# A change to a kernel

A Trainium2 kernel in raw Bass. Each change is traced through the code before it is run; then its result is given, and at the end why.

## The inputs

From the reference program:

~~~python
kernel_name = 'mk_lm_tower_d1_tok_ids512_r4_940e83'
~~~

The reference program's inputs, by name, type and shape:

~~~text
x: int32 [2, 2048]
L0_tok_embed_table: float32 [8000, 128]
L0_tok_conv_w: float32 [128, 3]
L0_tok_gamma: float32 [128]
L0_tok_beta: float32 [128]
L0_attn_ln1_w: float32 [128]
L0_attn_ln1_b: float32 [128]
L0_attn_in_proj_w: float32 [4, 512, 128]
L0_attn_conv_w: float32 [4, 256, 4]
L0_attn_conv_b: float32 [4, 256]
L0_attn_x_proj_w: float32 [4, 40, 256]
L0_attn_dt_proj_w: float32 [4, 256, 8]
L0_attn_dt_proj_b: float32 [4, 256]
L0_attn_A_log: float32 [4, 256, 16]
L0_attn_D_param: float32 [4, 256]
L0_attn_out_proj_w: float32 [4, 128, 256]
L0_attn_block_norm_w: float32 [4, 128]
L0_attn_norm_f_w: float32 [128]
L0_attn_ln2_w: float32 [128]
L0_attn_ln2_b: float32 [128]
L0_attn_fc1_w: float32 [512, 128]
L0_attn_fc1_b: float32 [512]
L0_attn_fc2_w: float32 [128, 512]
L0_attn_fc2_b: float32 [128]
L0_ffn_Wr: float32 [128, 8]
L0_ffn_br: float32 [8]
L0_ffn_W1: float32 [8, 128, 512]
L0_ffn_b1: float32 [8, 512]
L0_ffn_W2: float32 [8, 512, 128]
L0_ffn_b2: float32 [8, 128]
~~~

## The kernel

This version passes the check below. Parts that the changes do not touch are left out, as marked.

~~~python
from contextlib import ExitStack
import concourse.bass as bass
import numpy as np
from concourse import mybir
F32 = mybir.dt.float32
BF16 = mybir.dt.bfloat16
U32 = mybir.dt.uint32
ALU = mybir.AluOpType
ACT = mybir.ActivationFunctionType
AX = mybir.AxisListType.X
ds = bass.ds
P = 128
TC = 512
BATCH = 2
TOK = 4096
NCH = TOK // TC
CPB = NCH // BATCH
TT = TC // P
NL = 4
HV = 2
NS = 16
KC = 4
KT = 3
R = 8
DI = HV * P
UN = HV * NS
ITEMS = NL * NCH
E = 8
HB = 4
EPS = 1e-5
SMALL = 2.0 ** -12
SQRT_HALF = 0.5 ** 0.5
LOG_EXP = "natural_log_exp_and_others"
VEC = {}
_at = 0
for _name, _n in (("tok_w", KT), ("tok_gamma", 1), ("tok_beta", 1), ("ln1_w", 1), ("ln1_b", 1), ("norm_f", 1),
                  ("ln2_w", 1), ("ln2_b", 1), ("fc2_b", 1), ("block_norm", NL), ("fc1_b", HB),
                  ("conv_b", NL * HV), ("dt_b", NL * HV), ("D", NL * HV), ("b1", E * HB),
                  ("A", NL * HV * NS)):
    VEC[_name] = _at
    _at += _n
NVEC = _at
CON = {}
_at = 0
for _name, _n in (("ident", P), ("mean", P), ("center", P), ("pick", 2 * NS), ("keep", ITEMS), ("eps", 1), ("one", 1),
                  ("rank", E)):
    CON[_name] = _at
    _at += _n
NCON = _at
W_TAP, W_Z, W_X, W_DT = 0, KC * DI, KC * DI + DI, KC * DI + 2 * DI
NW = W_DT + DI
ND, NP = 4, 8
NB = 4
LEAD_B, LEAD_A, LAG = 3, 3, 4
FILLS = {0: [("C", 8)], 1: [("C", 9), ("stat", 0)], 2: [("C", 10)], 3: [("C", 11)], 4: [("C", 12), ("C", 13)],
         5: [("C", 14), ("z", 0)], 6: [("C", 15), ("z", 1)], 10: [("x", 0)], 14: [("x", 1)], 17: [("xd", 0)],
         19: [("dt", 0)], 20: [("dt", 1)]}
FILLS.update({24 + n: [("C", n)] for n in range(8)})
BANK_USES = [use for slot in sorted(FILLS) for use in FILLS[slot]]
BANK_AT = {use: k for k, use in enumerate(BANK_USES)}
NBU = len(BANK_USES)
FIRST_USES = [use for use in BANK_USES if use[0] != "C" or use[1] < 8]
FIRST_AT = {use: k for k, use in enumerate(FIRST_USES)}
LAST_AT = {use: k for k, use in enumerate([use for use in BANK_USES if use[0] == "C" and use[1] >= 8])}
def rounds(eng, one_round):
    one_round(0)
    with eng.Fori(1, CPB) as k:
        one_round(k)
def later(k):
    return not isinstance(k, int) or k > 0
def lm_tower(nc, tok, embed, vec, con, win_x, win_z, conv_w, xproj, dtw, outw, fc1, fc2, wr, br, w1, w2, b2, out):
    ctx = ExitStack()
    with ctx:
        def sb(name, shape, dt=F32):
            return ctx.enter_context(nc.sbuf_tensor(name, shape, dt))
        def sem(name):
            return ctx.enter_context(nc.semaphore(name))
        psum = ctx.enter_context(nc.psum_tensor("banks", [P, 8, TC], F32))
        def bank(b):
            return psum[:, b, :]
        h0_d = nc.dram_tensor("h0_scratch", [NCH, P, TC], F32, kind="Internal").ap()
        s_d = nc.dram_tensor("s_scratch", [NCH, P, TC], F32, kind="Internal").ap()
        w_d = nc.dram_tensor("front_scratch", [NL, P, NW], F32, kind="Internal").ap()
        V = sb("V", [P, NVEC])
# ... lines 85 to 87 left out
        meanw = Cn[:, CON["mean"]:CON["mean"] + P]
        center = Cn[:, CON["center"]:CON["center"] + P]
        eps = Cn[:, CON["eps"]:CON["eps"] + 1]
        one = Cn[:, CON["one"]:CON["one"] + 1]
        def v(name, k=0):
            return V[:, VEC[name] + k:VEC[name] + k + 1]
# ... lines 94 to 97 left out
        delta = sb("delta", [P, 2, HV, TC])
        du = sb("du", [P, 2, HV, TC])
        xs = sb("xs", [P, 2, HV, TC])
        zs = sb("zs", [P, 2, HV, TC])
# ... lines 102 to 105 left out
        hn = sb("hn", [P, KC - 1 + TC])
        h_init = sb("h_init", [P, HV, NS])
        sq = sb("sq", [P, TC])
        lnv = sb("lnv", [P, TC])
        rstd = sb("rstd", [P, TC])
        xd = sb("xd", [P, TC])
        rest = sb("rest", [96, TC])
        mid = sb("mid", [96, TC], BF16)
        ea = sb("ea", [P, HV, TC])
        pos = sb("pos", [P, HV, TC])
        w1p = sb("w1p", [P, HV, TC])
        lg = sb("lg", [P, HV, TC])
        small = sb("small", [P, HV, TC])
        small_pos = sb("small_pos", [P, HV, TC])
# ... lines 120 to 132 left out
        r_ready = sem("r_ready")
# ... lines 134 to 169 left out
                def one_round(k):
                    for s in range(2):
                        sp.wait_ge(q0["h0_made"][s], k + 1)
                        sp.dma_start(h0_d[k + s * CPB, :, :], s_h0[s])\
                          .then_inc(q0["h0_kept"][s], 16)
                        sp.wait_ge(q0["scl"][s], 3 * k + 2)
                        sp.dma_start(s_d[k + s * CPB, :, :], s_s[s])\
                          .then_inc(q0["s_kept"][s], 16)
# ... lines 178 to 199 left out
                def one_round(k):
                    for s in range(2):
                        pe.wait_ge(gathered[s], (k + 1) * 16 * TT)
                        for t in range(TT):
                            last = pe.transpose(bank(4 * s)[:, t * P:(t + 1) * P], g_tok[:, s, t * P:(t + 1) * P], ident)
                        last.then_inc(q0["turned"][s], 1)
                    for m, (src, ready, count) in enumerate(((ta, "tap2", k + 1), (s_h0, "h0_made", k + 1),
                                                             (s_s, "scl", 3 * k + 2)), 1):
                        for s in range(2):
                            pe.wait_ge(q0[ready][s], count)
                            pe.matmul(bank(4 * s + 1), center, src[s], start=True, stop=True)\
                              .then_inc(q0["cen"][s], 1)
                        for s in range(2):
                            pe.wait_ge(q0["sqd"][s], 3 * k + m)
                            pe.matmul(bank(4 * s + 2), meanw, s_sq[s], start=True, stop=True)\
                              .then_inc(q0["var"][s], 1)
# ... lines 216 to 299 left out
        squared = sem("squared")
        logged = sem("logged")
        rstd_in = sem("rstd_in")
        hist_in = sem("hist_in")
        hn_in = sem("hn_in")
        z_raw = sem("z_raw")
        xs_in = sem("xs_in")
        xd_in = sem("xd_in")
        part_in = sem("part_in")
        stack_in = sem("stack_in")
        abs_in = sem("abs_in")
        exp_in = sem("exp_in")
        plus_in = sem("plus_in")
        ln_in = sem("ln_in")
        half_sq = sem("half_sq")
        small_in = sem("small_in")
        err_in = sem("err_in")
        base_in = sem("base_in")
        soft = sem("soft")
        delta_in = sem("delta_in")
        du_in = sem("du_in")
        bank_full = sem("bank_full")
        bank_free = sem("bank_free")
# ... lines 323 to 331 left out
        yz_in = sem("yz_in")
        o_full = sem("o_full")
        def col(t, k):
            return t[:, ds(k, 1)] if not isinstance(k, int) else t[:, k:k + 1]
        def par(t, i, h):
            return t[:, i % 2, h, :]
        def par2(t, i):
            return t[:, i % 2, :, :]
        def chunk(i):
            return r[:, i % NCH, :]
        def place(i, use):
            if isinstance(i, int) and i in (-1, ITEMS - 1):
                return (FIRST_AT if i < 0 else LAST_AT)[use]
            return BANK_AT[use]
        def fill(i, use):
            if isinstance(i, int) and i < 0:
                return place(i, use)
            return NBU * i + len(FIRST_USES) + place(i, use)
        def shared(i, use):
            return bank(6 + place(i, use) % 2)
        Y, BB = (0, 1), (2, 3, 4, 5)
        with nc.Block() as block:
# ... lines 354 to 375 left out
            def _(pe):
                def take(i, use):
                    f = fill(i, use)
                    if not isinstance(f, int) or f >= 2:
                        pe.wait_ge(bank_free, f - 1)
                def bring(i, u):
                    g = UN * i + u
                    h, n = (u % UN) // NS, u % NS
                    ii = i + u // UN
                    if u % UN == 0:
                        pe.wait_ge(stack_in, ii + 1)
                    if not isinstance(g, int) or g >= NB:
                        pe.wait_ge(scanned, g - NB + 1)
                    pe.matmul(bank(BB[u % NB]), pick[:, n, :], par_s(ii), start=True, stop=True).then_inc(b_full, 1)
                def par_s(i):
                    return stack[:, i % 2, :]
                def bring_c(i, j, n, use):
                    take(i, use)
                    if n == 0:
                        pe.wait_ge(stack_in, j + 1)
                    pe.matmul(shared(i, use), pick[:, NS + n, :], par_s(j), start=True, stop=True)\
                      .then_inc(bank_full, 1)
                def add_up(i, u):
                    g, h, n = UN * i + u, u // NS, u % NS
                    if n == 0 and h == 0 and (not isinstance(i, int) or i > 0):
                        pe.wait_ge(yt_in, 2 * i - 1)
                    if n == 0 and h == 1 and (not isinstance(i, int) or i > 0):
                        pe.wait_ge(r_ready, NCH + i)
                    pe.wait_ge(prod_in, g + 1)
                    pe.matmul(bank(Y[h]), ident, prod[:, u % NP, :], start=(n == 0), stop=(n == NS - 1)).then_inc(prod_used, 1)
                def project(i):
                    pe.wait_ge(yz_in, 2 * i + 2)
                    pe.wait_ge(out_in, 16 * (i + 1))
                    for h in range(HV):
                        mm = pe.matmul(bank(Y[1]), wo[:, h, :], yz[:, h, :], start=(h == 0), stop=(h == HV - 1))
                    mm.then_inc(o_full, 1)
                def front(i, step):
                    j = i + 1
                    what, h = step[0], step[1]
                    if what == "stat":
                        take(i, ("stat", 0))
                        pe.wait_ge(squared, j + 1)
                        pe.matmul(shared(i, ("stat", 0)), meanw, sq[:, :], start=True, stop=True).then_inc(bank_full, 1)
                    elif what == "z":
                        take(i, ("z", h))
                        if h == 0:
                            pe.wait_ge(hn_in, j + 1)
                            pe.wait_ge(front_in, 16 * (j + 1))
                        pe.matmul(shared(i, ("z", h)), wf[:, W_Z + h * P:W_Z + h * P + P], hn[:, KC - 1:KC - 1 + TC],
                                  start=True, stop=True).then_inc(bank_full, 1)
                    elif what == "x":
                        k = step[2]
                        if k == 0:
                            take(i, ("x", h))
                        o = W_TAP + k * DI + h * P
                        mm = pe.matmul(shared(i, ("x", h)), wf[:, o:o + P], hn[:, k:k + TC],
                                       start=(k == 0), stop=(k == KC - 1))
                        if k == KC - 1:
                            mm.then_inc(bank_full, 1)
                    elif what == "xd":
                        if h == 0:
                            take(i, ("xd", 0))
                            pe.wait_ge(xs_in, 2 * j + 2)
                        mm = pe.matmul(shared(i, ("xd", 0)), wf[:, W_X + h * P:W_X + h * P + P], par(xs, j, h),
                                       start=(h == 0), stop=(h == HV - 1))
                        if h == HV - 1:
                            mm.then_inc(bank_full, 1)
                    elif what == "dt":
                        take(i, ("dt", h))
                        if h == 0:
                            pe.wait_ge(xd_in, j + 1)
                        pe.matmul(shared(i, ("dt", h)), wf[:, W_DT + h * P:W_DT + h * P + P], xd[:, :],
                                  start=True, stop=True).then_inc(bank_full, 1)
                FRONT = {1: [("stat", 0)], 5: [("z", 0)], 6: [("z", 1)], 16: [("xd", 0)], 17: [("xd", 1)],
                         19: [("dt", 0)], 20: [("dt", 1)]}
                FRONT.update({7 + 4 * h + k: [("x", h, k)] for h in range(HV) for k in range(KC)})
                def body(i, first, last):
                    for u in range(UN):
                        w = u - LAG
                        if w >= 0:
                            add_up(i, w)
                        elif not first:
                            add_up(i - 1, w + UN)
                        if u + LEAD_B < UN or not last:
                            bring(i, u + LEAD_B)
                        for use in FILLS.get(u, []):
                            if use[0] == "C" and (use[1] >= 8 or not last):
                                bring_c(i, i if use[1] >= 8 else i + 1, use[1], use)
                        if u == 7 and not first:
                            project(i - 1)
                        if not last:
                            for step in FRONT.get(u, []):
                                front(i, step)
                for slot in sorted(FRONT):
                    for step in FRONT[slot]:
                        front(-1, step)
                for n in range(8):
                    bring_c(-1, 0, n, ("C", n))
                for u in range(LEAD_B):
                    bring(0, u)
                body(0, True, False)
                with pe.Fori(1, ITEMS - 1) as i:
# ... lines 478 to 483 left out
            def _(act):
                def decays(i, u):
                    g, h, n = UN * i + u, (u % UN) // NS, u % NS
                    ii = i + u // UN
                    if u % UN == 0:
                        act.wait_ge(delta_in, ii + 1)
                    if not isinstance(g, int) or g >= ND:
                        act.wait_ge(scanned, g - ND + 1)
                    act.activation(decay[:, u % ND, :], par(delta, ii, h), ACT.Exp,
                                   scale=col(V, VEC["A"] + (ii // NCH) * UN + h * NS + n)).then_inc(decay_in, 1)
                def copy_c(i, j, n, use):
                    act.wait_ge(bank_full, fill(i, use) + 1)
                    if not isinstance(j, int) or j > 0:
                        act.wait_ge(prod_in, UN * (j - 1) + NS + n + 1)
                    act.activation(c_all[:, n, :], shared(i, use), ACT.Copy).then_inc(c_in, 1)
                    act.wait_ge(c_in, NS * j + n + 1)
                    act.sem_inc(bank_free, 1)
                def front(i, step):
                    j = i + 1
                    l = j // NCH
                    if step == "square":
                        act.wait_ge(r_ready, j + 1)
                        act.activation(sq[:, :], chunk(j), ACT.Square).then_inc(squared, 1)
                    elif step == "rstd":
                        act.wait_ge(bank_full, fill(i, ("stat", 0)) + 1)
                        act.activation(lnv[:, :], shared(i, ("stat", 0)), ACT.Ln, bias=eps).then_inc(bank_free, 1)
                        act.wait_ge(bank_free, fill(i, ("stat", 0)) + 1)
                        act.activation(rstd[:, :], lnv[:, :], ACT.Exp, scale=-0.5).then_inc(rstd_in, 1)
                    elif step in ("z0", "z1"):
                        h = int(step[1])
                        act.wait_ge(bank_full, fill(i, ("z", h)) + 1)
                        act.activation(ea[:, h, :], shared(i, ("z", h)), ACT.Copy).then_inc(bank_free, 1)
                    elif step == "silu":
                        if not isinstance(j, int) or j > 1:
                            act.wait_ge(yz_in, 2 * j - 2)
                        for h in range(HV):
                            act.wait_ge(bank_full, fill(i, ("x", h)) + 1)
                            act.activation(par(xs, j, h), shared(i, ("x", h)), ACT.Silu,
                                           bias=col(V, VEC["conv_b"] + l * HV + h)).then_inc(xs_in, 1)
                            act.wait_ge(xs_in, 2 * j + h + 1)
                            act.sem_inc(bank_free, 1)
                        act.activation(par2(zs, j), ea[:, :, :], ACT.Silu).then_inc(z_raw, 1)
                        act.preload_act_table_set(LOG_EXP)
                    elif step == "xd":
                        act.wait_ge(bank_full, fill(i, ("xd", 0)) + 1)
                        act.activation(xd[:, :], shared(i, ("xd", 0)), ACT.Copy).then_inc(xd_in, 1)
                        act.wait_ge(xd_in, j + 1)
                        act.sem_inc(bank_free, 1)
                    elif step in ("dt0", "dt1"):
                        h = int(step[2])
                        act.wait_ge(bank_full, fill(i, ("dt", h)) + 1)
                        if h == 0:
                            act.wait_ge(z_raw, j + 1)
                        dtb = col(V, VEC["dt_b"] + l * HV + h)
                        act.activation(ea[:, h, :], shared(i, ("dt", h)), ACT.Abs, bias=dtb).then_inc(abs_in, 1)
                        act.activation(pos[:, h, :], shared(i, ("dt", h)), ACT.Relu, bias=dtb).then_inc(bank_free, 1)
                    elif step == "exp":
                        act.wait_ge(abs_in, 2 * j + 2)
                        act.activation(ea[:, :, :], ea[:, :, :], ACT.Exp, scale=-1.0).then_inc(exp_in, 1)
                        act.wait_ge(exp_in, j + 1)
                        if not isinstance(j, int) or j > 0:
                            act.wait_ge(delta_in, j)
                        act.activation(small[:, :, :], ea[:, :, :], ACT.Square, scale=SQRT_HALF).then_inc(half_sq, 1)
                    elif step == "ln":
                        act.wait_ge(plus_in, j + 1)
                        act.activation(lg[:, :, :], w1p[:, :, :], ACT.Ln).then_inc(ln_in, 1)
                FRONT = {0: ["square"], 2: ["rstd"], 6: ["z0"], 7: ["z1"], 15: ["silu"], 18: ["xd"], 20: ["dt0"],
                         21: ["dt1"], 22: ["exp"], 24: ["ln"]}
                def body(i, first, last):
                    for u in range(UN):
                        if u + LEAD_A < UN or not last:
                            decays(i, u + LEAD_A)
                        if u == 0 and not first:
                            copy_c(i - 1, i, 7, ("C", 7))
                        for use in FILLS.get(u - 1, []):
                            if use[0] == "C" and (use[1] >= 8 or not last):
                                copy_c(i, i if use[1] >= 8 else i + 1, use[1], use)
                            elif use == ("stat", 0) and not last:
                                front(i, "rstd")
                            elif use[0] == "z" and not last:
                                front(i, "z%d" % use[1])
                        if not last:
                            for step in FRONT.get(u, []):
                                if step not in ("rstd", "z0", "z1"):
                                    front(i, step)
                act.preload_act_table_set(LOG_EXP)
                for slot in sorted(FRONT):
                    for step in FRONT[slot]:
                        front(-1, step)
                for n in range(8):
                    copy_c(-1, 0, n, ("C", n))
                for u in range(LEAD_A):
                    decays(0, u)
                body(0, True, False)
                with act.Fori(1, ITEMS - 1) as i:
# ... lines 579 to 581 left out
            def _(dve):
                def drive(i, u):
                    g, h = UN * i + u, (u % UN) // NS
                    ii = i + u // UN
                    if u % UN == 0:
                        dve.wait_ge(du_in, ii + 1)
                    dve.wait_ge(b_full, g + 1)
                    dve.tensor_tensor(bank(BB[u % NB]), par(du, ii, h), bank(BB[u % NB]), ALU.mult).then_inc(drive_in, 1)
                def scan(i, u, keeps):
                    g, h, n = UN * i + u, u // NS, u % NS
                    dve.wait_ge(decay_in, g + 1)
                    dve.wait_ge(drive_in, g + 1)
                    if not isinstance(g, int) or g >= NS:
                        dve.wait_ge(prod_in, g - NS + 1)
                    if n == 0 and (not isinstance(g, int) or g > 0):
                        dve.wait_ge(kept, 2 * i + h if h == 0 or keeps else 2 * i)
                    dve.tensor_tensor_scan(h_ring[:, n, :], decay[:, u % ND, :], bank(BB[u % NB]),
                                           h_init[:, h, n:n + 1], ALU.mult, ALU.add).then_inc(scanned, 1)
                def keep(i, h):
                    j = i + 1
                    dve.wait_ge(scanned, UN * i + NS * (h + 1))
                    dve.tensor_scalar(h_init[:, h, :], h_ring[:, :, TC - 1:TC].rearrange("p n a -> p (n a)"),
                                      col(Cn, CON["keep"] + j), None, ALU.mult).then_inc(kept, 1)
                def gate(i, h):
                    dve.wait_ge(prod_used, UN * i + NS * (h + 1))
                    dve.scalar_tensor_tensor(yt[:, :], par(xs, i, h), col(V, VEC["D"] + (i // NCH) * HV + h),
                                             bank(Y[h]), ALU.mult, ALU.add).then_inc(yt_in, 1)
                    dve.wait_ge(yt_in, 2 * i + h + 1)
                    if h == 0 and (not isinstance(i, int) or i > 0):
                        dve.wait_ge(o_full, i)
                    dve.tensor_tensor(yz[:, h, :], yt[:, :], par(zs, i, h), ALU.mult).then_inc(yz_in, 1)
                def residual(i):
                    dve.wait_ge(o_full, i + 1)
                    dve.tensor_tensor(chunk(i), chunk(i), bank(Y[1]), ALU.add).then_inc(r_ready, 1)
                def front(i, step):
                    j = i + 1
                    l = j // NCH
                    if step == "hn":
                        if not isinstance(j, int) or j > 0:
                            dve.wait_ge(bank_full, fill(i - 1, ("x", 1)) + 1)
                        dve.tensor_scalar(hn[:, 0:KC - 1], hn[:, TC:TC + KC - 1], col(Cn, CON["keep"] + j), None,
                                          ALU.mult).then_inc(hist_in, 1)
                        dve.wait_ge(hist_in, j + 1)
                        dve.wait_ge(rstd_in, j + 1)
                        dve.scalar_tensor_tensor(hn[:, KC - 1:KC - 1 + TC], chunk(j), col(V, VEC["block_norm"] + l),
                                                 rstd[:, :], ALU.mult, ALU.mult).then_inc(hn_in, 1)
                    elif step == "hi":
                        dve.wait_ge(xd_in, j + 1)
                        dve.tensor_copy(par_s(j, 0, 96), xd[0:96, :]).then_inc(part_in, 1)
                    elif step == "rest":
                        dve.wait_ge(part_in, 3 * j + 1)
                        dve.tensor_tensor(rest[:, :], xd[0:96, :], par_s(j, 0, 96), ALU.subtract).then_inc(part_in, 1)
                    elif step == "mid":
                        dve.wait_ge(part_in, 3 * j + 2)
                        dve.tensor_copy(mid[:, :], rest[:, :]).then_inc(part_in, 1)
                    elif step == "lo":
                        dve.wait_ge(part_in, 3 * j + 3)
                        dve.tensor_copy(par_s(j, 32, 64), mid[32:64, :])
                        dve.tensor_tensor(par_s(j, 64, 96), rest[64:96, :], mid[64:96, :], ALU.subtract)\
                           .then_inc(stack_in, 1)
                    elif step == "plus":
                        dve.wait_ge(exp_in, j + 1)
                        dve.tensor_scalar(w1p[:, :, :], ea[:, :, :], 1.0, None, ALU.add).then_inc(plus_in, 1)
                    elif step == "err":
                        dve.wait_ge(ln_in, j + 1)
                        dve.scalar_tensor_tensor(w1p[:, :, :], w1p[:, :, :], -1.0, ea[:, :, :], ALU.add, ALU.subtract)\
                           .then_inc(err_in, 1)
                    elif step == "diff":
                        dve.wait_ge(base_in, j + 1)
                        dve.tensor_tensor(lg[:, :, :], lg[:, :, :], w1p[:, :, :], ALU.subtract).then_inc(soft, 1)
                    elif step == "choose":
                        dve.wait_ge(soft, 2 * j + 1)
                        dve.scalar_tensor_tensor(lg[:, :, :], ea[:, :, :], SMALL, lg[:, :, :], ALU.is_ge, ALU.mult)\
                           .then_inc(soft, 1)
                    elif step == "delta":
                        dve.wait_ge(soft, 2 * j + 2)
                        dve.tensor_tensor(par2(delta, j), lg[:, :, :], small_pos[:, :, :], ALU.add).then_inc(delta_in, 1)
                    elif step == "du":
                        dve.wait_ge(delta_in, j + 1)
                        dve.tensor_tensor(par2(du, j), par2(delta, j), par2(xs, j), ALU.mult).then_inc(du_in, 1)
                def par_s(i, a, b):
                    return stack[a:b, i % 2, :]
                FRONT = {4: ["hn"], 18: ["hi"], 19: ["rest"], 20: ["mid"], 21: ["lo"], 23: ["plus"], 24: ["err"],
                         26: ["diff"], 27: ["choose"], 28: ["delta"], 29: ["du"]}
                def body(i, first, last):
                    for u in range(UN):
                        if u + 1 < UN or not last:
                            drive(i, u + 1)
                        if u == 0 and not first:
                            keep(i - 1, 1)
                        if u == NS and not last:
                            keep(i, 0)
                        scan(i, u, not last)
                        if u == 5 and not first:
                            gate(i - 1, 1)
                        if u == 9 and not first:
                            residual(i - 1)
                        if u == 22:
                            gate(i, 0)
                        if not last:
                            for step in FRONT.get(u, []):
                                front(i, step)
                for slot in sorted(FRONT):
                    for step in FRONT[slot]:
                        front(-1, step)
                drive(0, 0)
                body(0, True, False)
                with dve.Fori(1, ITEMS - 1) as i:
# ... lines 690 to 694 left out
            def _(pool):
                def weigh(i, u):
                    g, h, n = UN * i + u, u // NS, u % NS
                    if h == 0:
                        pool.wait_ge(c_in, NS * i + n + 1)
                    pool.wait_ge(scanned, g + 1)
                    if not isinstance(g, int) or g >= NP:
                        pool.wait_ge(prod_used, g - NP + 1)
                    pool.tensor_tensor(prod[:, u % NP, :], h_ring[:, n, :], c_all[:, n, :], ALU.mult).then_inc(prod_in, 1)
                def front(i, step):
                    j = i + 1
                    if step == "small":
                        pool.wait_ge(half_sq, j + 1)
                        pool.tensor_tensor(small[:, :, :], ea[:, :, :], small[:, :, :], ALU.subtract)\
                            .then_inc(small_in, 1)
                    elif step == "small_pos":
                        pool.wait_ge(small_in, j + 1)
                        pool.tensor_tensor(small_pos[:, :, :], small[:, :, :], pos[:, :, :], ALU.add)
                    elif step == "base":
                        pool.wait_ge(err_in, j + 1)
                        pool.tensor_tensor(w1p[:, :, :], w1p[:, :, :], small[:, :, :], ALU.add).then_inc(base_in, 1)
                FRONT = {22: ["small"], 23: ["small_pos"], 24: ["base"]}
                def body(i, last):
                    for u in range(UN):
                        weigh(i, u)
                        if not last:
                            for step in FRONT.get(u, []):
                                front(i, step)
                for slot in sorted(FRONT):
                    for step in FRONT[slot]:
                        front(-1, step)
                body(0, False)
                with pool.Fori(1, ITEMS - 1) as i:
                    body(i, False)
# ... lines 729 to 731 left out
def tail(nc, ctx, sem, bank, v, V, Cn, r, ident, meanw, center, eps, h0_d, s_d, fc1, fc2, wr, br, w1, w2, b2, out,
# ... lines 733 to 746 left out
    D = [delta[:, s, :, :] for s in range(2)]
# ... lines 748 to 762 left out
    lg = [route[:, s, 0] for s in range(2)]
# ... lines 764 to 767 left out
    def chunk_d(t, k, s):
        return t[k + s * CPB, :, :]
    def chunk(k, s):
        return r[:, k + s * CPB, :]
# ... lines 772 to 781 left out
            def one_round(k):
                for s in range(2):
                    if later(k):
                        sp.wait_ge(q["a1"][s], k)
                    if later(k):
                        sp.wait_ge(q["h1"][s], k)
                    sp.dma_start(s_in[s], chunk_d(s_d, k, s)).then_inc(q["s_in"][s], 16)
                    sp.dma_start(h0_in[s], chunk_d(h0_d, k, s)).then_inc(q["h0_in"][s], 16)
                for s in range(2):
                    sp.wait_ge(q["res"][s], k + 1)
                    sp.dma_start(out[k + s * CPB, :, :, :].rearrange("t p c -> p t c"),
                                 acc[s].rearrange("p (t c) -> p t c", t=TT)).then_inc(q["out_kept"][s], 16)
# ... lines 794 to 886 left out
                def square(m, s):
                    act.wait_ge(q["cen"][s], 2 * k + m)
                    act.activation(sqb[s], bank(4 * s + 1), ACT.Square).then_inc(q["sqd"][s], 1)
# ... lines 890 to 930 left out
                def each(f):
                    for s in range(2):
                        f(s)
# ... lines 934 to 941 left out
                def scaled(m, dst):
                    def f(s):
                        dve.wait_ge(q["rst"][s], 3 * k + m + 1)
                        dve.tensor_tensor(dst[s], bank(4 * s + 1), rsb[s], ALU.mult).then_inc(q["scl"][s], 1)
                    return f
# ... lines 947 to 995 left out
def kernel(**inputs):
# ... lines 997 to 999 left out
    def cols(x):
        return x.reshape(-1, P).T
# ... lines 1002 to 1039 left out
    args = [nc.dram_tensor(k, x.shape, mybir.dt.from_np(x.dtype), kind="ExternalInput").ap() for k, x in arrays.items()]
    args.append(nc.dram_tensor("out_0", (NCH, TT, P, P), F32, kind="ExternalOutput").ap())
# ... lines 1042 to 1045 left out
~~~

## The check

Each version is built for the chip and then run in the instruction-level simulator with its race detector on. The run must end, and the outputs must be finite and agree with the reference within bounds. A version can fail by a data race, a semaphore race, a deadlock, NaN or inf, wrong values, a read of memory that it has not written, or a refusal by the build. The simulator fills memory that was never written with NaN and refuses most reads of bytes that still belong to an earlier tile. The race detector takes semaphore waits and drains, with what follows from them, as order. Queue order serves between TensorE's matmuls and transposes, except in the row-tile case below; on another engine it does not order a compute instruction's write after an earlier compute instruction's read, whatever the distance. It also counts as data races, when nothing orders them, two engines on one PSUM bank and 32-partition quadrant, reads included; two matmuls from different row tiles of one tiling mode into one bank and quadrant; and two Pool instructions in which different Q7 cores both read or both write the same 16 partitions, the cores being counted from each operand's start partition. A wait on an engine's compute instruction covers its earlier compute instructions. Most reads of SBUF or PSUM bytes last written under another tensor's name are refused, padding included.

## Change 1, to the kernel above

~~~diff
--- before.py
+++ after.py
@@ -52,16 +52,18 @@
 ND, NP = 4, 8
 NB = 4
 LEAD_B, LEAD_A, LAG = 3, 3, 4
-FILLS = {0: [("C", 8)], 1: [("C", 9), ("stat", 0)], 2: [("C", 10)], 3: [("C", 11)], 4: [("C", 12), ("C", 13)],
-         5: [("C", 14), ("z", 0)], 6: [("C", 15), ("z", 1)], 10: [("x", 0)], 14: [("x", 1)], 17: [("xd", 0)],
-         19: [("dt", 0)], 20: [("dt", 1)]}
-FILLS.update({24 + n: [("C", n)] for n in range(8)})
+CF = 11
+FILLS = {0: [("C", 11), ("C", 12)], 1: [("C", 13)], 2: [("C", 14)], 3: [("C", 15)], 6: [("z", 0)], 7: [("z", 1)],
+         10: [("x", 0)], 13: [("x", 1)], 16: [("xd", 0)], 18: [("dt", 0)], 25: [("dt", 1)], 28: [("stat", 0)]}
+for _n in range(CF):
+    FILLS.setdefault(21 + _n, []).append(("C", _n))
 BANK_USES = [use for slot in sorted(FILLS) for use in FILLS[slot]]
 BANK_AT = {use: k for k, use in enumerate(BANK_USES)}
 NBU = len(BANK_USES)
-FIRST_USES = [use for use in BANK_USES if use[0] != "C" or use[1] < 8]
+FIRST_USES = ([("stat", -1)] + [(what, h) for what, h in BANK_USES if what in ("z", "x", "xd", "dt")]
+              + [("C", n) for n in range(CF)] + [("stat", 0)])
 FIRST_AT = {use: k for k, use in enumerate(FIRST_USES)}
-LAST_AT = {use: k for k, use in enumerate([use for use in BANK_USES if use[0] == "C" and use[1] >= 8])}
+LAST_AT = {use: k for k, use in enumerate([use for use in BANK_USES if use[0] == "C" and use[1] >= CF])}
 def rounds(eng, one_round):
     one_round(0)
     with eng.Fori(1, CPB) as k:
@@ -302,7 +304,7 @@
         rstd_in = sem("rstd_in")
         hist_in = sem("hist_in")
         hn_in = sem("hn_in")
-        z_raw = sem("z_raw")
+        z_in = sem("z_in")
         xs_in = sem("xs_in")
         xd_in = sem("xd_in")
         part_in = sem("part_in")
@@ -315,7 +317,8 @@
         small_in = sem("small_in")
         err_in = sem("err_in")
         base_in = sem("base_in")
-        soft = sem("soft")
+        diff_in = sem("diff_in")
+        chosen = sem("chosen")
         delta_in = sem("delta_in")
         du_in = sem("du_in")
         bank_full = sem("bank_full")
@@ -413,9 +416,9 @@
                     j = i + 1
                     what, h = step[0], step[1]
                     if what == "stat":
-                        take(i, ("stat", 0))
-                        pe.wait_ge(squared, j + 1)
-                        pe.matmul(shared(i, ("stat", 0)), meanw, sq[:, :], start=True, stop=True).then_inc(bank_full, 1)
+                        take(i, step)
+                        pe.wait_ge(squared, j + h + 2)
+                        pe.matmul(shared(i, step), meanw, sq[:, :], start=True, stop=True).then_inc(bank_full, 1)
                     elif what == "z":
                         take(i, ("z", h))
                         if h == 0:
@@ -446,9 +449,11 @@
                             pe.wait_ge(xd_in, j + 1)
                         pe.matmul(shared(i, ("dt", h)), wf[:, W_DT + h * P:W_DT + h * P + P], xd[:, :],
                                   start=True, stop=True).then_inc(bank_full, 1)
-                FRONT = {1: [("stat", 0)], 5: [("z", 0)], 6: [("z", 1)], 16: [("xd", 0)], 17: [("xd", 1)],
-                         19: [("dt", 0)], 20: [("dt", 1)]}
-                FRONT.update({7 + 4 * h + k: [("x", h, k)] for h in range(HV) for k in range(KC)})
+                FRONT = {6: [("z", 0)], 7: [("z", 1)], 15: [("xd", 0)], 16: [("xd", 1)], 18: [("dt", 0)],
+                         25: [("dt", 1)], 28: [("stat", 0)]}
+                for h in range(HV):
+                    for k, slot in enumerate((8, 9, 10, 10)):
+                        FRONT.setdefault(slot + 3 * h, []).append(("x", h, k))
                 def body(i, first, last):
                     for u in range(UN):
                         w = u - LAG
@@ -458,19 +463,22 @@
                             add_up(i - 1, w + UN)
                         if u + LEAD_B < UN or not last:
                             bring(i, u + LEAD_B)
-                        for use in FILLS.get(u, []):
-                            if use[0] == "C" and (use[1] >= 8 or not last):
-                                bring_c(i, i if use[1] >= 8 else i + 1, use[1], use)
-                        if u == 7 and not first:
-                            project(i - 1)
                         if not last:
                             for step in FRONT.get(u, []):
                                 front(i, step)
+                        for use in FILLS.get(u, []):
+                            if use[0] == "C" and (use[1] >= CF or not last):
+                                bring_c(i, i if use[1] >= CF else i + 1, use[1], use)
+                        if u == 12 and not first:
+                            project(i - 1)
+                front(-1, ("stat", -1))
                 for slot in sorted(FRONT):
                     for step in FRONT[slot]:
-                        front(-1, step)
-                for n in range(8):
+                        if step[0] != "stat":
+                            front(-1, step)
+                for n in range(CF):
                     bring_c(-1, 0, n, ("C", n))
+                front(-1, ("stat", 0))
                 for u in range(LEAD_B):
                     bring(0, u)
                 body(0, True, False)
@@ -485,8 +493,8 @@
                 def decays(i, u):
                     g, h, n = UN * i + u, (u % UN) // NS, u % NS
                     ii = i + u // UN
-                    if u % UN == 0:
-                        act.wait_ge(delta_in, ii + 1)
+                    if n == 0:
+                        act.wait_ge(delta_in, HV * ii + h + 1)
                     if not isinstance(g, int) or g >= ND:
                         act.wait_ge(scanned, g - ND + 1)
                     act.activation(decay[:, u % ND, :], par(delta, ii, h), ACT.Exp,
@@ -499,79 +507,85 @@
                     act.wait_ge(c_in, NS * j + n + 1)
                     act.sem_inc(bank_free, 1)
                 def front(i, step):
+                    what, h = step
                     j = i + 1
                     l = j // NCH
-                    if step == "square":
-                        act.wait_ge(r_ready, j + 1)
-                        act.activation(sq[:, :], chunk(j), ACT.Square).then_inc(squared, 1)
-                    elif step == "rstd":
-                        act.wait_ge(bank_full, fill(i, ("stat", 0)) + 1)
-                        act.activation(lnv[:, :], shared(i, ("stat", 0)), ACT.Ln, bias=eps).then_inc(bank_free, 1)
-                        act.wait_ge(bank_free, fill(i, ("stat", 0)) + 1)
+                    if what == "square":
+                        act.wait_ge(r_ready, j + h + 2)
+                        act.activation(sq[:, :], chunk(j + h + 1), ACT.Square).then_inc(squared, 1)
+                    elif what == "stat":
+                        act.wait_ge(bank_full, fill(i, step) + 1)
+                        act.activation(lnv[:, :], shared(i, step), ACT.Ln, bias=eps).then_inc(bank_free, 1)
+                        act.wait_ge(bank_free, fill(i, step) + 1)
                         act.activation(rstd[:, :], lnv[:, :], ACT.Exp, scale=-0.5).then_inc(rstd_in, 1)
-                    elif step in ("z0", "z1"):
-                        h = int(step[1])
+                    elif what == "z":
+                        if h == 0 and (not isinstance(j, int) or j > 1):
+                            act.wait_ge(yz_in, 2 * j - 2)
                         act.wait_ge(bank_full, fill(i, ("z", h)) + 1)
-                        act.activation(ea[:, h, :], shared(i, ("z", h)), ACT.Copy).then_inc(bank_free, 1)
-                    elif step == "silu":
-                        if not isinstance(j, int) or j > 1:
-                            act.wait_ge(yz_in, 2 * j - 2)
+                        act.activation(par(zs, j, h), shared(i, ("z", h)), ACT.Copy).then_inc(bank_free, 1)
+                    elif what == "silu":
                         for h in range(HV):
                             act.wait_ge(bank_full, fill(i, ("x", h)) + 1)
                             act.activation(par(xs, j, h), shared(i, ("x", h)), ACT.Silu,
                                            bias=col(V, VEC["conv_b"] + l * HV + h)).then_inc(xs_in, 1)
                             act.wait_ge(xs_in, 2 * j + h + 1)
                             act.sem_inc(bank_free, 1)
-                        act.activation(par2(zs, j), ea[:, :, :], ACT.Silu).then_inc(z_raw, 1)
+                        act.activation(par2(zs, j), par2(zs, j), ACT.Silu).then_inc(z_in, 1)
                         act.preload_act_table_set(LOG_EXP)
-                    elif step == "xd":
+                    elif what == "xd":
                         act.wait_ge(bank_full, fill(i, ("xd", 0)) + 1)
                         act.activation(xd[:, :], shared(i, ("xd", 0)), ACT.Copy).then_inc(xd_in, 1)
                         act.wait_ge(xd_in, j + 1)
                         act.sem_inc(bank_free, 1)
-                    elif step in ("dt0", "dt1"):
-                        h = int(step[2])
+                    elif what == "dt":
                         act.wait_ge(bank_full, fill(i, ("dt", h)) + 1)
-                        if h == 0:
-                            act.wait_ge(z_raw, j + 1)
+                        if not isinstance(j, int) or j > 0:
+                            act.wait_ge(delta_in, HV * (j - 1) + h + 1)
                         dtb = col(V, VEC["dt_b"] + l * HV + h)
                         act.activation(ea[:, h, :], shared(i, ("dt", h)), ACT.Abs, bias=dtb).then_inc(abs_in, 1)
                         act.activation(pos[:, h, :], shared(i, ("dt", h)), ACT.Relu, bias=dtb).then_inc(bank_free, 1)
-                    elif step == "exp":
-                        act.wait_ge(abs_in, 2 * j + 2)
-                        act.activation(ea[:, :, :], ea[:, :, :], ACT.Exp, scale=-1.0).then_inc(exp_in, 1)
-                        act.wait_ge(exp_in, j + 1)
-                        if not isinstance(j, int) or j > 0:
-                            act.wait_ge(delta_in, j)
-                        act.activation(small[:, :, :], ea[:, :, :], ACT.Square, scale=SQRT_HALF).then_inc(half_sq, 1)
-                    elif step == "ln":
-                        act.wait_ge(plus_in, j + 1)
-                        act.activation(lg[:, :, :], w1p[:, :, :], ACT.Ln).then_inc(ln_in, 1)
-                FRONT = {0: ["square"], 2: ["rstd"], 6: ["z0"], 7: ["z1"], 15: ["silu"], 18: ["xd"], 20: ["dt0"],
-                         21: ["dt1"], 22: ["exp"], 24: ["ln"]}
+                    elif what == "exp":
+                        act.wait_ge(abs_in, HV * j + h + 1)
+                        act.activation(ea[:, h, :], ea[:, h, :], ACT.Exp, scale=-1.0).then_inc(exp_in, 1)
+                        act.wait_ge(exp_in, HV * j + h + 1)
+                        act.activation(small[:, h, :], ea[:, h, :], ACT.Square, scale=SQRT_HALF).then_inc(half_sq, 1)
+                    elif what == "ln":
+                        act.wait_ge(plus_in, HV * j + h + 1)
+                        act.activation(lg[:, h, :], w1p[:, h, :], ACT.Ln).then_inc(ln_in, 1)
+                FRONT = {14: [("silu", 0)], 17: [("xd", 0)], 19: [("dt", 0)], 20: [("exp", 0)], 22: [("ln", 0)],
+                         26: [("dt", 1)], 27: [("exp", 1), ("square", 0)], 29: [("ln", 1)]}
                 def body(i, first, last):
                     for u in range(UN):
                         if u + LEAD_A < UN or not last:
                             decays(i, u + LEAD_A)
                         if u == 0 and not first:
-                            copy_c(i - 1, i, 7, ("C", 7))
+                            copy_c(i - 1, i, CF - 1, ("C", CF - 1))
                         for use in FILLS.get(u - 1, []):
-                            if use[0] == "C" and (use[1] >= 8 or not last):
-                                copy_c(i, i if use[1] >= 8 else i + 1, use[1], use)
-                            elif use == ("stat", 0) and not last:
-                                front(i, "rstd")
-                            elif use[0] == "z" and not last:
-                                front(i, "z%d" % use[1])
+                            if use[0] == "C" and (use[1] >= CF or not last):
+                                copy_c(i, i if use[1] >= CF else i + 1, use[1], use)
+                            elif use[0] in ("stat", "z", "dt") and use != ("dt", 0) and not last:
+                                front(i, use)
                         if not last:
                             for step in FRONT.get(u, []):
-                                if step not in ("rstd", "z0", "z1"):
+                                if step != ("dt", 1):
                                     front(i, step)
                 act.preload_act_table_set(LOG_EXP)
-                for slot in sorted(FRONT):
-                    for step in FRONT[slot]:
-                        front(-1, step)
-                for n in range(8):
+                front(-1, ("square", -1))
+                front(-1, ("stat", -1))
+                for h in range(HV):
+                    front(-1, ("z", h))
+                front(-1, ("silu", 0))
+                front(-1, ("xd", 0))
+                for h in range(HV):
+                    front(-1, ("dt", h))
+                for h in range(HV):
+                    front(-1, ("exp", h))
+                for h in range(HV):
+                    front(-1, ("ln", h))
+                front(-1, ("square", 0))
+                for n in range(CF):
                     copy_c(-1, 0, n, ("C", n))
+                front(-1, ("stat", 0))
                 for u in range(LEAD_A):
                     decays(0, u)
                 body(0, True, False)
@@ -583,8 +597,8 @@
                 def drive(i, u):
                     g, h = UN * i + u, (u % UN) // NS
                     ii = i + u // UN
-                    if u % UN == 0:
-                        dve.wait_ge(du_in, ii + 1)
+                    if u % NS == 0:
+                        dve.wait_ge(du_in, HV * ii + h + 1)
                     dve.wait_ge(b_full, g + 1)
                     dve.tensor_tensor(bank(BB[u % NB]), par(du, ii, h), bank(BB[u % NB]), ALU.mult).then_inc(drive_in, 1)
                 def scan(i, u, keeps):
@@ -613,7 +627,7 @@
                 def residual(i):
                     dve.wait_ge(o_full, i + 1)
                     dve.tensor_tensor(chunk(i), chunk(i), bank(Y[1]), ALU.add).then_inc(r_ready, 1)
-                def front(i, step):
+                def front(i, step, h=0):
                     j = i + 1
                     l = j // NCH
                     if step == "hn":
@@ -640,29 +654,32 @@
                         dve.tensor_tensor(par_s(j, 64, 96), rest[64:96, :], mid[64:96, :], ALU.subtract)\
                            .then_inc(stack_in, 1)
                     elif step == "plus":
-                        dve.wait_ge(exp_in, j + 1)
-                        dve.tensor_scalar(w1p[:, :, :], ea[:, :, :], 1.0, None, ALU.add).then_inc(plus_in, 1)
+                        dve.wait_ge(exp_in, HV * j + h + 1)
+                        dve.tensor_scalar(w1p[:, h, :], ea[:, h, :], 1.0, None, ALU.add).then_inc(plus_in, 1)
                     elif step == "err":
-                        dve.wait_ge(ln_in, j + 1)
-                        dve.scalar_tensor_tensor(w1p[:, :, :], w1p[:, :, :], -1.0, ea[:, :, :], ALU.add, ALU.subtract)\
+                        dve.wait_ge(ln_in, HV * j + h + 1)
+                        dve.scalar_tensor_tensor(w1p[:, h, :], w1p[:, h, :], -1.0, ea[:, h, :], ALU.add, ALU.subtract)\
                            .then_inc(err_in, 1)
                     elif step == "diff":
-                        dve.wait_ge(base_in, j + 1)
-                        dve.tensor_tensor(lg[:, :, :], lg[:, :, :], w1p[:, :, :], ALU.subtract).then_inc(soft, 1)
+                        dve.wait_ge(base_in, HV * j + h + 1)
+                        dve.tensor_tensor(lg[:, h, :], lg[:, h, :], w1p[:, h, :], ALU.subtract).then_inc(diff_in, 1)
                     elif step == "choose":
-                        dve.wait_ge(soft, 2 * j + 1)
-                        dve.scalar_tensor_tensor(lg[:, :, :], ea[:, :, :], SMALL, lg[:, :, :], ALU.is_ge, ALU.mult)\
-                           .then_inc(soft, 1)
+                        dve.wait_ge(diff_in, HV * j + h + 1)
+                        dve.scalar_tensor_tensor(lg[:, h, :], ea[:, h, :], SMALL, lg[:, h, :], ALU.is_ge, ALU.mult)\
+                           .then_inc(chosen, 1)
                     elif step == "delta":
-                        dve.wait_ge(soft, 2 * j + 2)
-                        dve.tensor_tensor(par2(delta, j), lg[:, :, :], small_pos[:, :, :], ALU.add).then_inc(delta_in, 1)
+                        dve.wait_ge(chosen, HV * j + h + 1)
+                        dve.tensor_tensor(par(delta, j, h), lg[:, h, :], small_pos[:, h, :], ALU.add)\
+                           .then_inc(delta_in, 1)
                     elif step == "du":
-                        dve.wait_ge(delta_in, j + 1)
-                        dve.tensor_tensor(par2(du, j), par2(delta, j), par2(xs, j), ALU.mult).then_inc(du_in, 1)
+                        dve.wait_ge(delta_in, HV * j + h + 1)
+                        dve.tensor_tensor(par(du, j, h), par(delta, j, h), par(xs, j, h), ALU.mult).then_inc(du_in, 1)
                 def par_s(i, a, b):
                     return stack[a:b, i % 2, :]
-                FRONT = {4: ["hn"], 18: ["hi"], 19: ["rest"], 20: ["mid"], 21: ["lo"], 23: ["plus"], 24: ["err"],
-                         26: ["diff"], 27: ["choose"], 28: ["delta"], 29: ["du"]}
+                FRONT = {1: [("hn", 0)], 18: [("hi", 0)], 19: [("rest", 0)], 20: [("mid", 0)],
+                         21: [("lo", 0), ("plus", 0)], 23: [("err", 0)], 25: [("diff", 0)], 26: [("choose", 0)],
+                         27: [("delta", 0)], 28: [("du", 0), ("plus", 1)], 30: [("err", 1)]}
+                LATE = {2: "diff", 3: "choose", 4: "delta", 5: "du"}
                 def body(i, first, last):
                     for u in range(UN):
                         if u + 1 < UN or not last:
@@ -672,18 +689,22 @@
                         if u == NS and not last:
                             keep(i, 0)
                         scan(i, u, not last)
-                        if u == 5 and not first:
+                        if u in LATE and not first:
+                            front(i - 1, LATE[u], 1)
+                        if u == 6 and not first:
                             gate(i - 1, 1)
-                        if u == 9 and not first:
+                        if u == 14 and not first:
                             residual(i - 1)
                         if u == 22:
                             gate(i, 0)
                         if not last:
-                            for step in FRONT.get(u, []):
-                                front(i, step)
+                            for step, h in FRONT.get(u, []):
+                                front(i, step, h)
                 for slot in sorted(FRONT):
-                    for step in FRONT[slot]:
-                        front(-1, step)
+                    for step, h in FRONT[slot]:
+                        front(-1, step, h)
+                for step in LATE.values():
+                    front(-1, step, 1)
                 drive(0, 0)
                 body(0, True, False)
                 with dve.Fori(1, ITEMS - 1) as i:
@@ -701,28 +722,27 @@
                     if not isinstance(g, int) or g >= NP:
                         pool.wait_ge(prod_used, g - NP + 1)
                     pool.tensor_tensor(prod[:, u % NP, :], h_ring[:, n, :], c_all[:, n, :], ALU.mult).then_inc(prod_in, 1)
-                def front(i, step):
+                def front(i, step, h):
                     j = i + 1
                     if step == "small":
-                        pool.wait_ge(half_sq, j + 1)
-                        pool.tensor_tensor(small[:, :, :], ea[:, :, :], small[:, :, :], ALU.subtract)\
+                        pool.wait_ge(half_sq, HV * j + h + 1)
+                        pool.tensor_tensor(small[:, h, :], ea[:, h, :], small[:, h, :], ALU.subtract)\
                             .then_inc(small_in, 1)
                     elif step == "small_pos":
-                        pool.wait_ge(small_in, j + 1)
-                        pool.tensor_tensor(small_pos[:, :, :], small[:, :, :], pos[:, :, :], ALU.add)
+                        pool.wait_ge(small_in, HV * j + h + 1)
+                        pool.tensor_tensor(small_pos[:, h, :], small[:, h, :], pos[:, h, :], ALU.add)
                     elif step == "base":
-                        pool.wait_ge(err_in, j + 1)
-                        pool.tensor_tensor(w1p[:, :, :], w1p[:, :, :], small[:, :, :], ALU.add).then_inc(base_in, 1)
-                FRONT = {22: ["small"], 23: ["small_pos"], 24: ["base"]}
+                        pool.wait_ge(err_in, HV * j + h + 1)
+                        pool.tensor_tensor(w1p[:, h, :], w1p[:, h, :], small[:, h, :], ALU.add).then_inc(base_in, 1)
+                FRONT = {21: ("small", 0), 22: ("small_pos", 0), 23: ("base", 0), 28: ("small", 1),
+                         29: ("small_pos", 1), 30: ("base", 1)}
                 def body(i, last):
                     for u in range(UN):
                         weigh(i, u)
-                        if not last:
-                            for step in FRONT.get(u, []):
-                                front(i, step)
+                        if not last and u in FRONT:
+                            front(i, *FRONT[u])
                 for slot in sorted(FRONT):
-                    for step in FRONT[slot]:
-                        front(-1, step)
+                    front(-1, *FRONT[slot])
                 body(0, False)
                 with pool.Fori(1, ITEMS - 1) as i:
                     body(i, False)
~~~

### Trace

1. The hunks, in order.
   - FILLS, FIRST_USES and LAST_AT are rebuilt around `CF = 11` (banks 6 and 7).
   - `z_raw` becomes `z_in`, and `soft` is split into `diff_in` and `chosen`.
   - PE: `stat` takes an item offset h. The FRONT slots move, front runs before `bring_c`, and `project` moves to u==12.
   - ACT: `decays` waits per half. `square`/`stat` run one item ahead, z is copied to `zs`, and dt/exp/ln run per half on `ea`, `pos`, `small`, `lg`.
   - DVE: `drive` and plus..du run per half. LATE runs half 1 in the next body, `hn` moves to slot 1, and gate and residual move to 6 and 14.
   - Pool: small, small_pos and base run per half.

2. Bank table. By slot the uses are C11 0, C12 1, C13 2, C14 3, C15 4, z0 5, z1 6, x0 7, x1 8, xd 9, dt0 10, C0..C3 11-14, dt1 15, C4 16, C5 17, C6 18, stat 19, C7..C10 20-23, so NBU=24. FIRST_USES is 1+7+11+1=20. Both are even, so `bank(6 + place % 2)` agrees with the parity of `fill`. The last item gives C11..C15 = 0..4, equal to BANK_AT. C10 of body 30 has fill 24*30+20+23=763, and C11 of body 31 has 764: contiguous.

3. Does PE fill in this order? x0 has k=0..3 at slots 8,9,10,10 and x1 at 11,12,13,13; xd is at 15 and 16, dt0 at 18. No C use falls between 8 and 18. At 25 front puts dt1 before C4, and at 28 stat before C7, as in the table. The prologue runs stat -1, z0, z1, x0, x1, xd, dt0, dt1, C0..C10, stat 0, the same as FIRST_USES.

4. Does ACT release in this order? Slot 0 copies C10. Slots 1-4 copy C11..C15, 7 and 8 take z0 and z1, 14 x0/x1, 17 xd, 19 dt0, 22-25 C0..C3, 26 dt1 then C4, 27 C5, 28 C6, 29 stat then C7, 30 C8, 31 C9. `use != ("dt", 0)` and `if step != ("dt", 1)` prevent doubles. Each `sem_inc(bank_free, 1)` follows a wait on its own activation (`c_in`, `xs_in`, `xd_in`), so it cannot overtake an attached increment. No semaphore race arises here.

5. Stat ahead. Prologue h=-1: `r_ready` >= 1, chunk(0), squared=1, and PE waits 0-1+2=1. h=0: chunk(1), PE waits 2. Body 0 does chunk(2) with wait 3. Body 6 takes chunk(8%8=0) at `r_ready` >= 9, which is NCH+1, so residual(0) is in. Body 30 computes an item 32 at `r_ready` >= 33; its value is finite and unread, since `hn` is skipped when last. PE's wait is 31+0+2=33, met by ACT's 33rd square.

6. Could that early stat overwrite `rstd` or `lnv` while in use? `hn` of item i+1 sits in body i slot 1 and waits `rstd_in` >= i+2. PE z waits `hn_in`, and ACT z waits that bank at slot 7. Slot 29's Ln and Exp come after, so both the DVE read of `rstd` and the Exp read of `lnv` are covered. The same chain holds in the prologue. `sq`: ACT waited on the stat's `bank_full` before the next square.

7. `hn` at slot 1: `dve.wait_ge(bank_full, fill(i - 1, ("x", 1)) + 1)` covers the old z and x matmuls; `hist_in` covers its own history read. `rstd_in` follows the square, which follows `r_ready` for that chunk.

8. z into `zs`. Item j-2 shares the slot; `act.wait_ge(yz_in, 2 * j - 2)` now stands before z0, ahead of both the zs and the later xs writes. For j=2 it needs 2, gate(0,1). In body i that is gate(i-1,1) at DVE 6, needing add_up(i-1,31) at PE slot 3; ACT reaches the wait at slot 7, having issued decays through 10. No circle. The in-place Silu reads copies made on the same queue, where issue order is not enough. The `xs_in` wait directly above it is on a later ACT instruction and covers both copies.

9. With `z_raw` gone, who protects `ea`? Nothing puts z there now. dt half h waits `delta_in` >= 2(j-1)+h+1. delta(j-1,h) stands behind `chosen`, `diff_in` and `base_in`; base follows small and small_pos on Pool. This releases `ea`, `pos`, `small`, `small_pos` and `lg` of that half. `z_in` has no waiter; gate's read of `zs` is behind later ACT increments such as `exp_in`.

10. Half counters: exp, plus, ln, err, base, diff, chosen, delta and du each fire (j,0) then (j,1), giving 2j+1 and 2j+2. LATE calls `front(i - 1, ..., 1)`, j=i, before half 0 of i+1 at 25-28: monotone. Body 31 still runs LATE, since it is gated only by `not first`. plus half 1 at DVE 28 overwrites `w1p`; its diff read at slot 2 is behind choose's `diff_in` wait. small_pos has no increment, yet delta is behind `base_in`, a later Pool instruction.

11. First use of half 1: `decays(i,16)` at ACT slot 13 wants `delta_in` 2i+2, given at DVE 4. `drive(i,16)` at DVE 15 wants `du_in` 2i+2, given at 5. Half 0 of i+1: decays at ACT 29 wants delta from DVE 27, and drive at DVE 31 wants du from 28. In the prologue all LATE steps precede `drive(0,0)`.

12. Deadlock walk for half 0: ACT exp 20, Pool small 21, DVE plus 21, ACT ln 22, DVE err 23, Pool base 23, DVE diff 25. ACT 22 copies C0 first; PE C0 at 21 needs `stack_in` from DVE 21, whose scan needs decays from ACT 18. Half 1: PE dt1 25, ACT 26, exp 27, DVE plus 28, ACT ln 29, DVE err 30, Pool base 30, DVE diff next slot 2. All run forward. Prologue ln1 waits plus1, behind du0, base0, err0 and ln0: resolved.

13. Does a tight take stall? C12 at PE slot 0 needs C10 copied at ACT slot 0, after decays(3) waiting on scan(i-1,31). DVE 31 needs PE brings only from slots up to 29. C7 at PE 28 needs C6 at ACT 28, needing PE 27, Pool weigh 22 and scan 27. C15 at ACT 4 needs weigh(i-1,31), behind Pool base at 30, behind DVE err at 30. Each is met.

14. Bank 1: project at PE 12 waits `yz_in` 2i (DVE 6); residual at DVE 14 waits `o_full` i; add_up(i,16) at PE 20 waits `r_ready` NCH+i. gate(i,0) at 22 still has `o_full` i. Ordered throughout.

15. c_all: copying C_n of i+1 waits `prod_in` 32i+16+n+1; ACT asks at slot 22+n (21+n for C12..C15, counted on from body i), Pool delivers at 16+n. `c_in` still rises in n order. The new operands are slices of existing SBUF tiles from partition 0, with GpSimd kept off PSUM.

16. The SP weight reloads and the PE/ACT/DVE ends of the loop are left out; no verdict is drawn from them.

17. Weighing: no failure follows from printed lines. The riskiest new access is ACT's z copy into `zs`, closed by the moved `yz_in` wait and, for the in-place Silu, by `act.wait_ge(xs_in, 2 * j + h + 1)`. The forecast is that the version passes.

Verdict before the run: it passes the check (chance of passing: 87 in 100).

### Result

The version passed the check.

## Why change 1 passed

A near version deadlocked:

~~~text
DeadlockException: Deadlock detected!
simulate(): machine quiescent with 10 timeline(s) still parked — deadlock:
  Core 0: DVE waits for PE, PE waits for ACT, ACT waits for DVE.
  The program has branches, so an instruction said to be still to come may never run.
  Core 0: DVE is stuck at I-2865 (TensorTensor, kernel.py:601): b_full (Sem166) is 39 and must be >= 40. PE I-928 (Matmult, kernel.py:392) adds 1 on each pass of its loop, and PE is stuck in that loop at I-984; 60 more instructions would add to it.
[cut]
~~~

From that version to this one (the hunks that bear on the fault; 3 others are left out):

~~~diff
--- before.py
+++ after.py
@@ -54,6 +54,6 @@
 LEAD_B, LEAD_A, LAG = 3, 3, 4
 CF = 11
-FILLS = {0: [("C", 11), ("C", 12)], 1: [("C", 13)], 2: [("z", 0), ("C", 14)], 3: [("z", 1), ("C", 15)],
-         7: [("x", 0)], 11: [("x", 1)], 15: [("xd", 0)], 17: [("dt", 0)], 25: [("dt", 1)], 28: [("stat", 0)]}
+FILLS = {0: [("C", 11), ("C", 12)], 1: [("C", 13)], 2: [("C", 14)], 3: [("C", 15)], 6: [("z", 0)], 7: [("z", 1)],
+         10: [("x", 0)], 13: [("x", 1)], 16: [("xd", 0)], 18: [("dt", 0)], 25: [("dt", 1)], 28: [("stat", 0)]}
 for _n in range(CF):
     FILLS.setdefault(21 + _n, []).append(("C", _n))
@@ -450,7 +450,9 @@
                         pe.matmul(shared(i, ("dt", h)), wf[:, W_DT + h * P:W_DT + h * P + P], xd[:, :],
                                   start=True, stop=True).then_inc(bank_full, 1)
-                FRONT = {2: [("z", 0)], 3: [("z", 1)], 14: [("xd", 0)], 15: [("xd", 1)], 17: [("dt", 0)],
+                FRONT = {6: [("z", 0)], 7: [("z", 1)], 15: [("xd", 0)], 16: [("xd", 1)], 18: [("dt", 0)],
                          25: [("dt", 1)], 28: [("stat", 0)]}
-                FRONT.update({4 + 4 * h + k: [("x", h, k)] for h in range(HV) for k in range(KC)})
+                for h in range(HV):
+                    for k, slot in enumerate((8, 9, 10, 10)):
+                        FRONT.setdefault(slot + 3 * h, []).append(("x", h, k))
                 def body(i, first, last):
                     for u in range(UN):
~~~

The place to look at is ACT's first z copy. Before writing `zs`, ACT runs `act.wait_ge(yz_in, 2 * j - 2)`. In body 1, j=2, so it needs 2, which `gate(0, 1)` gives in DVE slot 6, after `drive(1, 7)`.

The near version filled z0 in PE slot 2 and z1 in slot 3. z1 is place 5, so its fill is 24+20+5=49, and `pe.wait_ge(bank_free, f - 1)` wants 48. That includes z0's release, fill 47. ACT's z0 waits for the gate, and DVE first waits for `drive(1, 7)`: `b_full` 40, added by `bring(1, 7)` in PE slot 4. The message shows 39, exactly `bring(1, 6)` from slot 3, before z1's take. I-984 is likely that take.

Here `6: [("z", 0)], 7: [("z", 1)]` in `FILLS`, with the matching PE slots, breaks the circle. z0 needs C14 free and z1 needs C15 free, at ACT slots 3 and 4. The first take that needs z0 released is x0's, in PE slot 8, long after `bring(1, 7)`. ACT reaches z0 in slot 7, where `decays(1, 10)` needs scan 6, which precedes the gate. The rule comes from the code's waits and in-order issue; the message confirms the circle.

The trace in hindsight. The forecast was right. Step 8 decided it: it placed the `yz_in` wait at ACT slot 7 against the gate at DVE slot 6 and the last `add_up` at PE slot 3. It left out the leg that the near run exposes: PE's `take` on z0's release, first met at x0 in slot 8, and `bring(1, 7)` in slot 4. Step 13, on tight takes, skipped z and x as well. The result settles the simulator's view of the printed waits and of the left-out reloads that step 16 set aside; a chip run is not run.

To carry over. When a buffer-reuse wait is moved ahead of the copy that frees a shared PSUM bank, find the first later `take` that needs that release, and check that PE has by then issued every `bring` that DVE needs to reach the awaited gate.
